# First-unit load split in two, earlier aggregate split in each chunk, and a reordered last-chunk tail across ScalarE, VectorE and TensorE

A Trainium2 kernel in raw Bass, reviewed for correctness before it was run.

## The reference

~~~python
import numpy as np
import jax
import jax.numpy as jnp
def _softmax(x, axis=-1):
    return jax.nn.softmax(x, axis=axis)
def _gelu(x):
    return jax.nn.gelu(x, approximate=True)
def _silu(x):
    return jax.nn.silu(x)
def _sigmoid(x):
    return jax.nn.sigmoid(x)
def _layernorm(x, axis=-1, eps=1e-05):
    m = jnp.mean(x, axis=axis, keepdims=True)
    v = jnp.var(x, axis=axis, keepdims=True)
    return (x - m) / jnp.sqrt(v + eps)
def _scatter_add(tgt, idx, src, axis=0):
    return tgt.at[idx].add(src)
def _segment_sum(src, seg, n):
    return jax.ops.segment_sum(src, seg, n)
kernel_name = 'mk_adj_resnorm_d1_adj_r2_91486c'
def setup_inputs(seed: int=0):
    np.random.seed(seed)
    _w = jnp.asarray
    def _rec_inputs():
        import jax
        import jax.numpy as jnp
        _gk = jax.random.key(seed)
        x = -0.0005207 + 1.001 * jax.random.normal(jax.random.fold_in(_gk, 1), (4096, 128), jnp.float32)
        _w = (1.0 + jnp.arange(4096, dtype=jnp.float32)) ** (-0.5)
        _w = _w / _w.mean()
        _pij = jnp.clip(0.000976562 * _w[:, None] * _w[None, :], 0.0, 1.0)
        _a = jax.random.uniform(jax.random.fold_in(_gk, 2), (4096, 4096)) < _pij
        _a = jnp.logical_or(_a, jnp.eye(4096, dtype=bool))
        _af = _a.astype(jnp.float32)
        _af = _af * jax.random.uniform(jax.random.fold_in(_gk, 3), (4096, 4096), jnp.float32, 0.05, 1)
        adj = _af
        return (x, adj)
    x, adj = _rec_inputs()
    def _L0_gnn_setup():
        import jax, jax.numpy as jnp
        import numpy as np
        N = 4096
        D = 128
        L = 3
        def _cxin_conv(x, a, eps, W, b):
            ax = a @ x
            h = ax + (1.0 + eps[0]) * ax
            for i in range(L):
                h = jax.nn.relu(h @ W[i].T + b[i])
            return h
        key = jax.random.key(seed)
        ks = jax.random.split(key, 8)
        s = 1.0 / np.sqrt(D)
        return {'x1': jax.random.normal(ks[0], (N, D), jnp.float32), 'x2': jax.random.normal(ks[1], (N, D), jnp.float32), 'G1': jax.random.uniform(ks[2], (N, N), jnp.float32), 'G2': jax.random.uniform(ks[3], (N, N), jnp.float32), 'eps1': jnp.zeros((1,), jnp.float32), 'eps2': jnp.zeros((1,), jnp.float32), 'W1': jax.random.normal(ks[4], (L, D, D), jnp.float32) * s, 'b1': jnp.zeros((L, D), jnp.float32), 'W2': jax.random.normal(ks[5], (L, D, D), jnp.float32) * s, 'b2': jnp.zeros((L, D), jnp.float32), 'Wm': jax.random.normal(ks[6], (D, 2 * D), jnp.float32) * (1.0 / np.sqrt(2 * D)), 'bm': jnp.zeros((D,), jnp.float32)}
    _L0_gnn_all = _L0_gnn_setup()
    _L0_gnn_in = {k: v for k, v in _L0_gnn_all.items() if k in ('x2', 'eps1', 'eps2', 'W1', 'b1', 'W2', 'b2', 'Wm', 'bm')}
    del _L0_gnn_all
    return {'x': x, 'adj': adj, 'L0_gnn_x2': _L0_gnn_in['x2'], 'L0_gnn_eps1': _L0_gnn_in['eps1'], 'L0_gnn_eps2': _L0_gnn_in['eps2'], 'L0_gnn_W1': _L0_gnn_in['W1'], 'L0_gnn_b1': _L0_gnn_in['b1'], 'L0_gnn_W2': _L0_gnn_in['W2'], 'L0_gnn_b2': _L0_gnn_in['b2'], 'L0_gnn_Wm': _L0_gnn_in['Wm'], 'L0_gnn_bm': _L0_gnn_in['bm']}
def reference(x, adj, L0_gnn_x2, L0_gnn_eps1, L0_gnn_eps2, L0_gnn_W1, L0_gnn_b1, L0_gnn_W2, L0_gnn_b2, L0_gnn_Wm, L0_gnn_bm):
    import jax
    import jax.numpy as jnp
    def _L0_gnn_ref(x1, x2, G1, G2, eps1, eps2, W1, b1, W2, b2, Wm, bm):
        import jax, jax.numpy as jnp
        import numpy as np
        N = 4096
        D = 128
        L = 3
        def _cxin_conv(x, a, eps, W, b):
            ax = a @ x
            h = ax + (1.0 + eps[0]) * ax
            for i in range(L):
                h = jax.nn.relu(h @ W[i].T + b[i])
            return h
        out1 = _cxin_conv(x1, G1, eps1, W1, b1)
        out2 = _cxin_conv(x2, G2, eps2, W2, b2)
        merged = jnp.concatenate((out1, out2), axis=1)
        return merged @ Wm.T + bm
    x = _layernorm(x + _L0_gnn_ref(x, L0_gnn_x2, adj, adj, L0_gnn_eps1, L0_gnn_eps2, L0_gnn_W1, L0_gnn_b1, L0_gnn_W2, L0_gnn_b2, L0_gnn_Wm, L0_gnn_bm), axis=-1)
    return x
_drawn_inputs = setup_inputs
def setup_inputs(seed=0):
    import zlib
    import numpy as np
    out = dict(_drawn_inputs(seed))
    spreads = {'L0_gnn_b1': (0.0, 0.1), 'L0_gnn_b2': (0.0, 0.1), 'L0_gnn_bm': (0.0, 0.1)}
    factors = {}
    for name, (base, spread) in spreads.items():
        noise = np.random.default_rng([zlib.crc32(name.encode()), seed]).standard_normal(out[name].shape)
        drawn = base * np.exp(spread * noise) if base else spread * noise
        out[name] = jnp.asarray(drawn.astype(out[name].dtype))
    for name, factor in factors.items():
        out[name] = (out[name] * factor).astype(out[name].dtype)
    return out
~~~

## The kernel before

This version passed the check below.

~~~python
from contextlib import ExitStack
import concourse.bass as bass
from concourse import mybir
ALU = mybir.AluOpType
ACT = mybir.ActivationFunctionType
F32 = mybir.dt.float32
F32R = mybir.dt.float32r
P = 128
BRANCHES = 2
LN_EPS = 1e-5
def gnn_resnorm_kernel(nc: bass.Bass, adj_tiles, x1, x2, eps, w_in_out, bias_cols, bm, out):
    CHUNKS, UNITS, _, KU, C = adj_tiles.shape
    N, D = x1.shape
    LAYERS = bias_cols.shape[2]
    KT = N // P
    GU = 2
    GROUPS = UNITS // GU
    RING = 8
    AHEAD = RING // GU
    Q = C // P
    NW = BRANCHES * LAYERS + BRANCHES
    XRING = 4
    SPLITS = LAYERS + 1
    LAST = CHUNKS - 1
    assert D == P and UNITS % RING == 0 and C * 4 == 2048
    WHOLE = slice(0, C)
    LEFT, RIGHT = slice(0, C // 2), slice(C // 2, C)
    BR0, BR1, BR1_RIGHT = range(3)
    branch = [0, 1, 1]
    x_units = [x.rearrange("(p k) d -> p k d", p=P) for x in (x1, x2)]
    rows = "(c m q) d -> c m q d"
    x_rows = x1.rearrange(rows, c=CHUNKS, q=Q)
    out_rows = out.rearrange(rows, c=CHUNKS, q=Q)
    with ExitStack() as ctx:
        def sb(name, shape, dt=F32):
            return ctx.enter_context(nc.sbuf_tensor(name, shape, dt))
        def psum(name, shape):
            return ctx.enter_context(nc.psum_tensor(name, shape, F32))
        def sem(name):
            return ctx.enter_context(nc.semaphore(name))
        def sems(name, n):
            return [sem(f"{name}{i}") for i in range(n)]
        adj_raw = sb("adj_raw", [P, RING, KU * C])
        adj_hi = sb("adj_hi", [P, RING, KU * C], F32R)
        adj_lo = sb("adj_lo", [P, RING, KU * C], F32R)
        x_raw = sb("x_raw", [P, XRING, BRANCHES, KU, D])
        x_hi = sb("x_hi", [P, BRANCHES, KT, D], F32R)
        x_lo = sb("x_lo", [P, BRANCHES, KT, D], F32R)
        w_raw = sb("w_raw", [P, NW, D])
        w_split = sb("w_split", [P, NW, 2, D], F32R)
        bias = sb("bias", [P, BRANCHES, LAYERS])
        eps_raw = sb("eps_raw", [P, BRANCHES])
        scale = sb("scale", [P, BRANCHES])
        ln_eps = sb("ln_eps", [P, 1])
        bm_rows = sb("bm_rows", [P, Q, D])
        h = sb("h", [P, BRANCHES, C])
        h_hi = sb("h_hi", [P, BRANCHES, C], F32R)
        h_lo = sb("h_lo", [P, BRANCHES, C], F32R)
        resid = sb("resid", [P, Q, D])
        y = sb("y", [P, Q, D])
        normed = sb("normed", [P, Q, D])
        stats = sb("stats", [P, Q, 6])
        mean_var = sb("mean_var", [P, Q, 2])
        std = sb("std", [P, Q])
        rstd = sb("rstd", [P, Q])
        agg = [psum(f"agg{s}", [P, C]) for s in range(3)]
        layer = [psum(f"layer{s}", [P, C]) for s in range(3)]
        merged = psum("merged", [P, Q, 2, D])
        adj_loaded = sems("adj_loaded", RING)
        adj_hi_ready = sem("adj_hi_ready")
        adj_lo_ready = sem("adj_lo_ready")
        group_done = sem("group_done")
        x_loaded = sems("x_loaded", XRING)
        x_hi_ready = sem("x_hi_ready")
        x_lo_ready = sem("x_lo_ready")
        w_loaded = sem("w_loaded")
        w_hi_ready = sem("w_hi_ready")
        w_lo_ready = sem("w_lo_ready")
        small_loaded = sem("small_loaded")
        scale_ready = sem("scale_ready")
        ln_eps_ready = sem("ln_eps_ready")
        bm_loaded = sem("bm_loaded")
        agg0_done = sem("agg0_done")
        agg1_last_done = sems("agg1_last_done", 2)
        layer_done = sems("layer_done", 3)
        h_ready = sems("h_ready", 3)
        h_hi_ready = sems("h_hi_ready", 3)
        h_lo_ready = sems("h_lo_ready", 3)
        merge_done = sem("merge_done")
        resid_loaded = sem("resid_loaded")
        resid_ready = sem("resid_ready")
        y_part_ready = sem("y_part_ready")
        y_ready = sem("y_ready")
        stats_ready = sem("stats_ready")
        mean_var_ready = sem("mean_var_ready")
        std_ready = sem("std_ready")
        rstd_ready = sem("rstd_ready")
        normed_ready = sem("normed_ready")
        stored = sem("stored")
        stored_last = sems("stored_last", 2)
        def first(c):
            return isinstance(c, int) and c == 0
        def count(s, c, per_chunk, k):
            return k if s == BR1_RIGHT else c * per_chunk + k
        def halves(c):
            if isinstance(c, int) and c == LAST:
                return [(BR0, WHOLE), (BR1, LEFT), (BR1_RIGHT, RIGHT)]
            return [(BR0, WHOLE), (BR1, WHOLE)]
        def layer_bank(c, s, l):
            return agg[s] if isinstance(c, int) and c == LAST and l % 2 else layer[s]
        block = ctx.enter_context(nc.Block())
        @block.sync
        def _(sp):
            def load_unit(c, u):
                if not (first(c) and u < RING):
                    sp.wait_ge(adj_lo_ready, c * UNITS + (u - RING + 1))
                sp.dma_start(adj_raw[:, u % RING, :],
                             adj_tiles[bass.ds(c, 1), u].rearrange("a p k i -> p (a k i)")
                             ).then_inc(adj_loaded[u % RING], 16)
            def load_x(u):
                if u >= XRING:
                    sp.wait_ge(x_lo_ready, u - XRING + 1)
                for b in range(BRANCHES):
                    sp.dma_start(x_raw[:, u % XRING, b], x_units[b][:, u * KU:(u + 1) * KU, :]
                                 ).then_inc(x_loaded[u % XRING], 16)
            for u in range(UNITS):
                load_x(u)
                load_unit(0, u)
                if u == AHEAD:
                    sp.dma_start(w_raw[:, :, :], w_in_out).then_inc(w_loaded, 16)
                    sp.dma_start(bias[:, :, :], bias_cols).then_inc(small_loaded, 16)
                    sp.dma_start(eps_raw[:, :], eps.rearrange("(a b) -> a b", a=1).to_broadcast([P, BRANCHES])
                                 ).then_inc(small_loaded, 16)
                    sp.dma_start(bm_rows[:, :, :],
                                 bm.rearrange("(a q d) -> a q d", a=1, q=1).to_broadcast([P, Q, D])
                                 ).then_inc(bm_loaded, 16)
            with sp.Fori(1, CHUNKS) as c:
                for u in range(UNITS):
                    load_unit(c, u)
            for half in range(2):
                at = slice(half * Q // 2, (half + 1) * Q // 2)
                sp.wait_ge(normed_ready, LAST * Q + at.stop)
                sp.dma_start(out_rows[LAST][:, at, :], normed[:, at, :]).then_inc(stored_last[half], 16)
            for half in range(2):
                sp.wait_ge(stored_last[half], 16)
        @block.gpsimd
        def _(pool):
            def residual(c):
                pool.dma_start(resid[:, :, :], x_rows[bass.ds(c, 1)].rearrange("a m q d -> (a m) q d")
                               ).then_inc(resid_loaded, 16)
                pool.wait_ge(resid_loaded, c * 16 + 16)
                nc.gpsimd.tensor_tensor(resid[:, :, :], resid[:, :, :], bm_rows[:, :, :],
                                        ALU.add).then_inc(resid_ready, 1)
            def store(c):
                pool.wait_ge(normed_ready, (c + 1) * Q)
                pool.dma_start(out_rows[bass.ds(c, 1)].rearrange("a m q d -> (a m) q d"), normed[:, :, :]
                               ).then_inc(stored, 16)
            pool.wait_ge(bm_loaded, 16)
            residual(0)
            with pool.Fori(1, CHUNKS) as c:
                pool.wait_ge(y_part_ready, c)
                residual(c)
                store(c - 1)
            pool.wait_ge(stored, 16 * LAST)
        @block.scalar
        def _(act):
            def split_x(u):
                act.wait_ge(x_loaded[u % XRING], 16 * BRANCHES * (u // XRING + 1))
                nc.scalar.activation(x_hi[:, :, u * KU:(u + 1) * KU, :], x_raw[:, u % XRING], ACT.Copy
                                     ).then_inc(x_hi_ready, 1)
            def split_unit(c, u):
                act.wait_ge(adj_loaded[u % RING], c * (16 * UNITS // RING) + 16 * (u // RING + 1))
                nc.scalar.activation(adj_hi[:, u % RING, :], adj_raw[:, u % RING, :], ACT.Copy
                                     ).then_inc(adj_hi_ready, 1)
            def split_group(c, g):
                if not (first(c) and g < AHEAD):
                    act.wait_ge(group_done, c * GROUPS + (g - AHEAD + 1))
                for u in range(g * GU, (g + 1) * GU):
                    if first(c):
                        split_x(u)
                    split_unit(c, u)
            def split_agg(c, s, at):
                if s == BR0:
                    act.wait_ge(agg0_done, c + 1)
                elif isinstance(c, int) and c == LAST:
                    act.wait_ge(agg1_last_done[s - BR1], 1)
                else:
                    act.wait_ge(group_done, (c + 1) * GROUPS)
                if not first(c):
                    act.wait_ge(merge_done, c)
                b = branch[s]
                nc.scalar.activation(h_hi[:, b, at], agg[s][:, at], ACT.Copy, scale=scale[:, b:b + 1]
                                     ).then_inc(h_hi_ready[s], 1)
            def relu(c, s, at, l):
                b, bank = branch[s], layer_bank(c, s, l)
                act.wait_ge(layer_done[s], count(s, c, LAYERS, l + 1))
                nc.scalar.activation(h_hi[:, b, at], bank[:, at], ACT.Relu, bias=bias[:, b, l:l + 1]
                                     ).then_inc(h_hi_ready[s], 1)
                nc.scalar.activation(h[:, b, at], bank[:, at], ACT.Relu, bias=bias[:, b, l:l + 1]
                                     ).then_inc(h_ready[s], 1)
            def deviation(tiles, stats_count):
                act.wait_ge(mean_var_ready, stats_count)
                nc.scalar.activation(std[:, tiles], mean_var[:, tiles, 1], ACT.Sqrt, bias=ln_eps[:, :]
                                     ).then_inc(std_ready, 1)
            def chunk(c):
                for g in range(GROUPS):
                    split_group(c, g)
                    if g == AHEAD - 2:
                        for s, at in halves(None):
                            split_agg(c - 1, s, at)
                    if AHEAD - 1 <= g < AHEAD - 1 + LAYERS:
                        for s, at in halves(None):
                            relu(c - 1, s, at, g - (AHEAD - 1))
                deviation(slice(0, Q), c * Q)
            act.wait_ge(ln_eps_ready, 1)
            nc.scalar.activation(std[:, 0:1], ln_eps[:, :], ACT.Sqrt)
            for g in range(GROUPS):
                split_group(0, g)
                if g == AHEAD - 1:
                    act.wait_ge(w_loaded, 16)
                    nc.scalar.activation(w_split[:, :, 0, :], w_raw[:, :, :], ACT.Copy).then_inc(w_hi_ready, 1)
            act.wait_ge(small_loaded, 32)
            act.wait_ge(scale_ready, 1)
            with act.Fori(1, LAST) as c:
                chunk(c)
            chunk(LAST)
            br0, left, right = halves(LAST)
            split_agg(LAST, *br0)
            relu(LAST, *br0, 0)
            split_agg(LAST, *left)
            relu(LAST, *br0, 1)
            relu(LAST, *left, 0)
            relu(LAST, *br0, 2)
            relu(LAST, *left, 1)
            split_agg(LAST, *right)
            relu(LAST, *left, 2)
            relu(LAST, *right, 0)
            relu(LAST, *right, 1)
            deviation(slice(0, Q // 2), LAST * Q + Q // 2)
            relu(LAST, *right, 2)
            deviation(slice(Q // 2, Q), CHUNKS * Q)
        @block.vector
        def _(dve):
            def split_x(u):
                dve.wait_ge(x_hi_ready, u + 1)
                at = slice(u * KU, (u + 1) * KU)
                nc.vector.tensor_tensor(x_lo[:, :, at, :], x_raw[:, u % XRING], x_hi[:, :, at, :].bitcast(F32),
                                        ALU.subtract).then_inc(x_lo_ready, 1)
            def split_group(c, g):
                for u in range(g * GU, (g + 1) * GU):
                    if first(c):
                        split_x(u)
                    dve.wait_ge(adj_hi_ready, c * UNITS + (u + 1))
                    nc.vector.tensor_tensor(adj_lo[:, u % RING, :], adj_raw[:, u % RING, :],
                                            adj_hi[:, u % RING, :].bitcast(F32), ALU.subtract
                                            ).then_inc(adj_lo_ready, 1)
            def split_agg(c, s, at):
                b = branch[s]
                dve.wait_ge(h_hi_ready[s], count(s, c, SPLITS, 1))
                nc.vector.scalar_tensor_tensor(h_lo[:, b, at], agg[s][:, at], scale[:, b:b + 1],
                                               h_hi[:, b, at].bitcast(F32), ALU.mult, ALU.subtract
                                               ).then_inc(h_lo_ready[s], 1)
            def split_layer(c, s, at, l):
                b = branch[s]
                dve.wait_ge(h_ready[s], count(s, c, LAYERS, l + 1))
                nc.vector.tensor_tensor(h_lo[:, b, at], h[:, b, at], h_hi[:, b, at].bitcast(F32), ALU.subtract
                                        ).then_inc(h_lo_ready[s], 1)
            def add_residual(c, tiles, n):
                dve.wait_ge(merge_done, n + 1)
                dve.wait_ge(resid_ready, c + 1)
                nc.vector.tensor_tensor(y[:, tiles, :], merged[:, tiles, 0, :], resid[:, tiles, :], ALU.add
                                        ).then_inc(y_part_ready, 1)
                dve.wait_ge(y_part_ready, n + 1)
                nc.vector.tensor_tensor(y[:, tiles, :], merged[:, tiles, 1, :], y[:, tiles, :], ALU.add
                                        ).then_inc(y_ready, 1)
            def row_stats(tiles, n):
                dve.wait_ge(y_ready, n + 1)
                for q in range(tiles.start, tiles.stop):
                    nc.vector.bn_stats(stats[:, q, :], y[:, q, :]).then_inc(stats_ready, 1)
            def aggregate_stats(tiles):
                for q in range(tiles.start, tiles.stop):
                    nc.vector.bn_aggr(mean_var[:, q, :], stats[:, q, :]).then_inc(mean_var_ready, 1)
            def normalize(c, tiles, n):
                dve.wait_ge(std_ready, n + 1)
                nc.vector.reciprocal(rstd[:, tiles], std[:, tiles]).then_inc(rstd_ready, 1)
                dve.wait_ge(rstd_ready, n + 1)
                if not first(c):
                    dve.wait_ge(stored, 16 * c)
                for q in range(tiles.start, tiles.stop):
                    nc.vector.tensor_scalar(normed[:, q, :], y[:, q, :], mean_var[:, q, 0:1], rstd[:, q:q + 1],
                                            ALU.subtract, ALU.mult).then_inc(normed_ready, 1)
            def chunk(c):
                tiles = slice(0, Q)
                for g in range(GROUPS):
                    split_group(c, g)
                    if g == AHEAD - 2:
                        for s, at in halves(None):
                            split_agg(c - 1, s, at)
                    if AHEAD - 1 <= g < AHEAD - 1 + LAYERS:
                        for s, at in halves(None):
                            split_layer(c - 1, s, at, g - (AHEAD - 1))
                    if g == GROUPS - 2:
                        add_residual(c - 1, tiles, c - 1)
                        row_stats(tiles, c - 1)
                        dve.wait_ge(stats_ready, c * Q)
                aggregate_stats(tiles)
                normalize(c - 1, tiles, c - 1)
            nc.vector.memset(ln_eps[:, :], LN_EPS).then_inc(ln_eps_ready, 1)
            for g in range(GROUPS):
                split_group(0, g)
                if g == AHEAD - 1:
                    dve.wait_ge(w_hi_ready, 1)
                    nc.vector.tensor_tensor(w_split[:, :, 1, :], w_raw[:, :, :], w_split[:, :, 0, :].bitcast(F32),
                                            ALU.subtract).then_inc(w_lo_ready, 1)
                    dve.wait_ge(small_loaded, 32)
                    nc.vector.tensor_scalar(scale[:, :], eps_raw[:, :], 1.0, 1.0, ALU.add, ALU.add
                                            ).then_inc(scale_ready, 1)
            dve.wait_ge(scale_ready, 1)
            with dve.Fori(1, LAST) as c:
                chunk(c)
            chunk(LAST)
            br0, left, right = halves(LAST)
            low, high = slice(0, Q // 2), slice(Q // 2, Q)
            split_agg(LAST, *br0)
            split_layer(LAST, *br0, 0)
            split_agg(LAST, *left)
            split_layer(LAST, *br0, 1)
            split_layer(LAST, *left, 0)
            split_layer(LAST, *br0, 2)
            split_layer(LAST, *left, 1)
            split_agg(LAST, *right)
            split_layer(LAST, *left, 2)
            split_layer(LAST, *right, 0)
            add_residual(LAST, low, LAST)
            split_layer(LAST, *right, 1)
            row_stats(low, LAST)
            dve.wait_ge(stats_ready, LAST * Q + low.stop)
            aggregate_stats(low)
            split_layer(LAST, *right, 2)
            normalize(LAST, low, LAST)
            add_residual(LAST, high, CHUNKS)
            row_stats(high, CHUNKS)
            dve.wait_ge(stats_ready, CHUNKS * Q)
            aggregate_stats(high)
            normalize(LAST, high, CHUNKS)
        @block.tensor
        def _(pe):
            def operands(b, u, k, at):
                kt = u * KU + k
                cols = slice(k * C + at.start, k * C + at.stop)
                return (kt, x_hi[:, b, kt, :], x_lo[:, b, kt, :],
                        adj_hi[:, u % RING, cols], adj_lo[:, u % RING, cols])
            def multiply(s, at, units):
                for u in units:
                    for k in range(KU):
                        kt, xh, xl, ah, al = operands(branch[s], u, k, at)
                        nc.tensor.matmul(agg[s][:, at], xh, ah, start=kt == 0, stop=False)
                        nc.tensor.matmul(agg[s][:, at], xh, al, start=False, stop=False)
                        mm = nc.tensor.matmul(agg[s][:, at], xl, ah, start=False, stop=kt == KT - 1)
                return mm
            def first_unit():
                pe.wait_ge(x_hi_ready, 1)
                pe.wait_ge(adj_hi_ready, 1)
                for b in range(BRANCHES):
                    for k in range(KU):
                        kt, xh, xl, ah, al = operands(b, 0, k, WHOLE)
                        nc.tensor.matmul(agg[b][:, :], xh, ah, start=kt == 0, stop=False)
                pe.wait_ge(x_lo_ready, 1)
                for b in range(BRANCHES):
                    for k in range(KU):
                        kt, xh, xl, ah, al = operands(b, 0, k, WHOLE)
                        nc.tensor.matmul(agg[b][:, :], xl, ah, start=False, stop=False)
                pe.wait_ge(adj_lo_ready, 1)
                for b in range(BRANCHES):
                    for k in range(KU):
                        kt, xh, xl, ah, al = operands(b, 0, k, WHOLE)
                        nc.tensor.matmul(agg[b][:, :], xh, al, start=False, stop=False)
            def group(c, g):
                pe.wait_ge(adj_lo_ready, c * UNITS + (g + 1) * GU)
                for s, at in halves(c):
                    if g == 0 and not first(c) and s != BR1_RIGHT:
                        pe.wait_ge(h_lo_ready[s], c * SPLITS - (SPLITS - 1))
                    mm = multiply(s, at, range(g * GU, (g + 1) * GU))
                    if g == GROUPS - 1 and s == BR0:
                        mm.then_inc(agg0_done, 1)
                mm.then_inc(group_done, 1)
            def run_layer(c, s, at, l):
                w = branch[s] * LAYERS + l
                w_hi, w_lo = w_split[:, w, 0, :], w_split[:, w, 1, :]
                b, bank = branch[s], layer_bank(c, s, l)
                if l == 0 or bank is not layer_bank(c, s, l - 1):
                    pe.wait_ge(h_hi_ready[s], count(s, c, SPLITS, l + 1))
                else:
                    pe.wait_ge(h_ready[s], count(s, c, LAYERS, l))
                nc.tensor.matmul(bank[:, at], w_lo, h_hi[:, b, at], start=True, stop=False)
                nc.tensor.matmul(bank[:, at], w_hi, h_hi[:, b, at], start=False, stop=False)
                pe.wait_ge(h_lo_ready[s], count(s, c, SPLITS, l + 1))
                nc.tensor.matmul(bank[:, at], w_hi, h_lo[:, b, at], start=False, stop=True
                                 ).then_inc(layer_done[s], 1)
            def merge(c, tiles, streams):
                for q in range(tiles.start, tiles.stop):
                    cols = slice(q * P, (q + 1) * P)
                    for s in streams:
                        b = branch[s]
                        w = BRANCHES * LAYERS + b
                        if q == tiles.start:
                            pe.wait_ge(h_lo_ready[s], count(s, c, SPLITS, SPLITS))
                        nc.tensor.matmul(merged[:, q, :, :], h_hi[:, b, cols], w_split[:, w, :, :],
                                         start=b == 0, stop=False)
                        mm = nc.tensor.matmul(merged[:, q, 0, :], h_lo[:, b, cols], w_split[:, w, 0, :],
                                              start=False, stop=b == BRANCHES - 1)
                mm.then_inc(merge_done, 1)
            def chunk(c, groups):
                for g in groups:
                    group(c, g)
                    if g < LAYERS:
                        for s, at in halves(None):
                            run_layer(c - 1, s, at, g)
                    if g == LAYERS:
                        if not (isinstance(c, int) and c == 1):
                            pe.wait_ge(y_ready, c - 1)
                        merge(c - 1, slice(0, Q), (BR0, BR1))
            first_unit()
            for u in range(1, UNITS - GU):
                pe.wait_ge(x_lo_ready, u + 1)
                pe.wait_ge(adj_lo_ready, u + 1)
                for s in (BR0, BR1):
                    mm = multiply(s, WHOLE, [u])
                if u % GU == GU - 1:
                    mm.then_inc(group_done, 1)
            pe.wait_ge(x_lo_ready, UNITS)
            group(0, GROUPS - 1)
            pe.wait_ge(w_lo_ready, 1)
            chunk(1, range(GROUPS))
            with pe.Fori(2, LAST) as c:
                chunk(c, range(GROUPS))
            chunk(LAST, range(GROUPS - AHEAD))
            br0, left, right = halves(LAST)
            tail = range((GROUPS - AHEAD) * GU, UNITS)
            pe.wait_ge(adj_lo_ready, CHUNKS * UNITS)
            multiply(*br0, tail).then_inc(agg0_done, 1)
            multiply(*left, tail[:RING // 2])
            run_layer(LAST, *br0, 0)
            multiply(*left, tail[RING // 2:]).then_inc(agg1_last_done[0], 1)
            multiply(*right, tail[:2])
            run_layer(LAST, *br0, 1)
            multiply(*right, tail[2:4])
            run_layer(LAST, *left, 0)
            multiply(*right, tail[4:6])
            run_layer(LAST, *br0, 2)
            run_layer(LAST, *left, 1)
            multiply(*right, tail[6:]).then_inc(agg1_last_done[1], 1)
            run_layer(LAST, *left, 2)
            run_layer(LAST, *right, 0)
            pe.wait_ge(y_ready, LAST)
            merge(LAST, slice(0, Q // 2), (BR0, BR1))
            run_layer(LAST, *right, 1)
            run_layer(LAST, *right, 2)
            merge(LAST, slice(Q // 2, Q), (BR0, BR1_RIGHT))
def kernel(x, adj, L0_gnn_x2, L0_gnn_eps1, L0_gnn_eps2, L0_gnn_W1, L0_gnn_b1, L0_gnn_W2, L0_gnn_b2,
           L0_gnn_Wm, L0_gnn_bm):
    import numpy as np
    import concourse.bacc as bacc
    from concourse.bass_utils import run_bass_kernel_spmd
    N, D = x.shape
    C, KU = 512, 2
    chunks, q, units = N // C, C // P, N // (P * KU)
    adj_tiles = np.asarray(adj).reshape(chunks, P, q, P, units, KU).transpose(0, 4, 3, 5, 2, 1)
    adj_tiles = adj_tiles.reshape(chunks, units, P, KU, C)
    w_layers = np.concatenate([np.asarray(L0_gnn_W1), np.asarray(L0_gnn_W2)]).transpose(2, 0, 1)
    w_merge = np.asarray(L0_gnn_Wm).reshape(D, 2, D).transpose(2, 1, 0)
    arrays = {
        "adj_tiles": adj_tiles,
        "x1": np.asarray(x),
        "x2": np.asarray(L0_gnn_x2),
        "eps": np.concatenate([np.asarray(L0_gnn_eps1), np.asarray(L0_gnn_eps2)]),
        "w_in_out": np.concatenate([w_layers, w_merge], axis=1),
        "bias_cols": np.stack([np.asarray(L0_gnn_b1), np.asarray(L0_gnn_b2)]).transpose(2, 0, 1),
        "bm": np.asarray(L0_gnn_bm),
    }
    arrays = {name: np.ascontiguousarray(a) for name, a in arrays.items()}
    nc = bacc.Bacc("TRN2", target_bir_lowering=False, num_devices=1)
    args = [nc.dram_tensor(name, a.shape, mybir.dt.from_np(a.dtype), kind="ExternalInput").ap()
            for name, a in arrays.items()]
    args.append(nc.dram_tensor("out", (N, D), F32, kind="ExternalOutput").ap())
    gnn_resnorm_kernel(nc, *args)
    return run_bass_kernel_spmd(nc, [arrays], core_ids=[0]).results[0]["out"]
~~~

## The change

The change aims to shorten the start, the chunk boundaries and the end of the kernel. The first adjacency unit is loaded and rounded in two halves, so TensorE can begin on `k == 0` before the rest has arrived. The aggregate of the previous chunk is split one group earlier, so `agg` is free sooner for the next chunk. In the last chunk TensorE takes units as they become ready, and the right-half layers go ahead of the layer-norm work, whose normalisation moves to the end.

~~~diff
--- before.py
+++ after.py
@@ -66,8 +66,10 @@
         agg = [psum(f"agg{s}", [P, C]) for s in range(3)]
         layer = [psum(f"layer{s}", [P, C]) for s in range(3)]
         merged = psum("merged", [P, Q, 2, D])
         adj_loaded = sems("adj_loaded", RING)
+        adj_first_loaded = sem("adj_first_loaded")
+        adj_first_hi = sem("adj_first_hi")
         adj_hi_ready = sem("adj_hi_ready")
         adj_lo_ready = sem("adj_lo_ready")
         group_done = sem("group_done")
         x_loaded = sems("x_loaded", XRING)
@@ -113,8 +115,13 @@
         def _(sp):
             def load_unit(c, u):
                 if not (first(c) and u < RING):
                     sp.wait_ge(adj_lo_ready, c * UNITS + (u - RING + 1))
+                if first(c) and u == 0:
+                    sp.dma_start(adj_raw[:, 0, 0:C], adj_tiles[0, 0, :, 0, :]).then_inc(adj_first_loaded, 16)
+                    sp.dma_start(adj_raw[:, 0, C:], adj_tiles[0, 0, :, 1:, :].rearrange("p k i -> p (k i)")
+                                 ).then_inc(adj_loaded[0], 16)
+                    return
                 sp.dma_start(adj_raw[:, u % RING, :],
                              adj_tiles[bass.ds(c, 1), u].rearrange("a p k i -> p (a k i)")
                              ).then_inc(adj_loaded[u % RING], 16)
             def load_x(u):
@@ -168,10 +175,15 @@
                 act.wait_ge(x_loaded[u % XRING], 16 * BRANCHES * (u // XRING + 1))
                 nc.scalar.activation(x_hi[:, :, u * KU:(u + 1) * KU, :], x_raw[:, u % XRING], ACT.Copy
                                      ).then_inc(x_hi_ready, 1)
             def split_unit(c, u):
+                start = 0
+                if first(c) and u == 0:
+                    act.wait_ge(adj_first_loaded, 16)
+                    nc.scalar.activation(adj_hi[:, 0, 0:C], adj_raw[:, 0, 0:C], ACT.Copy).then_inc(adj_first_hi, 1)
+                    start = C
                 act.wait_ge(adj_loaded[u % RING], c * (16 * UNITS // RING) + 16 * (u // RING + 1))
-                nc.scalar.activation(adj_hi[:, u % RING, :], adj_raw[:, u % RING, :], ACT.Copy
+                nc.scalar.activation(adj_hi[:, u % RING, start:], adj_raw[:, u % RING, start:], ACT.Copy
                                      ).then_inc(adj_hi_ready, 1)
             def split_group(c, g):
                 if not (first(c) and g < AHEAD):
                     act.wait_ge(group_done, c * GROUPS + (g - AHEAD + 1))
@@ -204,9 +216,9 @@
                                      ).then_inc(std_ready, 1)
             def chunk(c):
                 for g in range(GROUPS):
                     split_group(c, g)
-                    if g == AHEAD - 2:
+                    if g == AHEAD - 3:
                         for s, at in halves(None):
                             split_agg(c - 1, s, at)
                     if AHEAD - 1 <= g < AHEAD - 1 + LAYERS:
                         for s, at in halves(None):
@@ -235,10 +247,10 @@
             split_agg(LAST, *right)
             relu(LAST, *left, 2)
             relu(LAST, *right, 0)
             relu(LAST, *right, 1)
+            relu(LAST, *right, 2)
             deviation(slice(0, Q // 2), LAST * Q + Q // 2)
-            relu(LAST, *right, 2)
             deviation(slice(Q // 2, Q), CHUNKS * Q)
         @block.vector
         def _(dve):
             def split_x(u):
@@ -292,9 +304,9 @@
             def chunk(c):
                 tiles = slice(0, Q)
                 for g in range(GROUPS):
                     split_group(c, g)
-                    if g == AHEAD - 2:
+                    if g == AHEAD - 3:
                         for s, at in halves(None):
                             split_agg(c - 1, s, at)
                     if AHEAD - 1 <= g < AHEAD - 1 + LAYERS:
                         for s, at in halves(None):
@@ -330,19 +342,19 @@
             split_layer(LAST, *left, 1)
             split_agg(LAST, *right)
             split_layer(LAST, *left, 2)
             split_layer(LAST, *right, 0)
+            split_layer(LAST, *right, 1)
             add_residual(LAST, low, LAST)
-            split_layer(LAST, *right, 1)
+            split_layer(LAST, *right, 2)
             row_stats(low, LAST)
             dve.wait_ge(stats_ready, LAST * Q + low.stop)
             aggregate_stats(low)
-            split_layer(LAST, *right, 2)
-            normalize(LAST, low, LAST)
             add_residual(LAST, high, CHUNKS)
             row_stats(high, CHUNKS)
             dve.wait_ge(stats_ready, CHUNKS * Q)
             aggregate_stats(high)
+            normalize(LAST, low, LAST)
             normalize(LAST, high, CHUNKS)
         @block.tensor
         def _(pe):
             def operands(b, u, k, at):
@@ -359,11 +371,11 @@
                         mm = nc.tensor.matmul(agg[s][:, at], xl, ah, start=False, stop=kt == KT - 1)
                 return mm
             def first_unit():
                 pe.wait_ge(x_hi_ready, 1)
-                pe.wait_ge(adj_hi_ready, 1)
-                for b in range(BRANCHES):
-                    for k in range(KU):
+                for k in range(KU):
+                    pe.wait_ge(*((adj_first_hi, 1) if k == 0 else (adj_hi_ready, 1)))
+                    for b in range(BRANCHES):
                         kt, xh, xl, ah, al = operands(b, 0, k, WHOLE)
                         nc.tensor.matmul(agg[b][:, :], xh, ah, start=kt == 0, stop=False)
                 pe.wait_ge(x_lo_ready, 1)
                 for b in range(BRANCHES):
@@ -436,26 +448,28 @@
                 chunk(c, range(GROUPS))
             chunk(LAST, range(GROUPS - AHEAD))
             br0, left, right = halves(LAST)
             tail = range((GROUPS - AHEAD) * GU, UNITS)
-            pe.wait_ge(adj_lo_ready, CHUNKS * UNITS)
-            multiply(*br0, tail).then_inc(agg0_done, 1)
-            multiply(*left, tail[:RING // 2])
+            for u in tail:
+                pe.wait_ge(adj_lo_ready, LAST * UNITS + u + 1)
+                mm = multiply(*br0, [u])
+            mm.then_inc(agg0_done, 1)
+            multiply(*left, tail[:4])
             run_layer(LAST, *br0, 0)
-            multiply(*left, tail[RING // 2:]).then_inc(agg1_last_done[0], 1)
+            multiply(*left, tail[4:]).then_inc(agg1_last_done[0], 1)
+            run_layer(LAST, *br0, 1)
             multiply(*right, tail[:2])
-            run_layer(LAST, *br0, 1)
+            run_layer(LAST, *left, 0)
             multiply(*right, tail[2:4])
-            run_layer(LAST, *left, 0)
+            run_layer(LAST, *br0, 2)
             multiply(*right, tail[4:6])
-            run_layer(LAST, *br0, 2)
             run_layer(LAST, *left, 1)
             multiply(*right, tail[6:]).then_inc(agg1_last_done[1], 1)
             run_layer(LAST, *left, 2)
             run_layer(LAST, *right, 0)
+            run_layer(LAST, *right, 1)
             pe.wait_ge(y_ready, LAST)
             merge(LAST, slice(0, Q // 2), (BR0, BR1))
-            run_layer(LAST, *right, 1)
             run_layer(LAST, *right, 2)
             merge(LAST, slice(Q // 2, Q), (BR0, BR1_RIGHT))
 def kernel(x, adj, L0_gnn_x2, L0_gnn_eps1, L0_gnn_eps2, L0_gnn_W1, L0_gnn_b1, L0_gnn_W2, L0_gnn_b2,
            L0_gnn_Wm, L0_gnn_bm):
~~~

## The check

The check is the build for the chip, then a run in the instruction-level simulator with its race detector on. The run must end, and the outputs must be finite and agree with the reference within bounds. The ways it can end:

A. it passes
B. a data race: two accesses to the same memory (SBUF, PSUM or DRAM) that nothing orders, a PSUM bank conflict among them
C. a semaphore race: a wait that different increments can meet, or an increment or clear that is not ordered with a wait and can change what the wait sees
D. deadlock or hang: instructions wait on each other for ever, whether the build finds the cycle, the simulator stops, or the run times out
E. NaN or inf turns up in an output or on the way
F. wrong values: finite, but they differ from the reference by more than the check allows
G. a read of memory that was never written or still holds another tile's data, or an access out of bounds
H. the build refuses the kernel: no space, an operand or instruction that the hardware rules do not allow, or a check of the builder such as low-precision accumulation
I. the chip stops the program with an error

## The review, before the run

Constants: CHUNKS 8, UNITS 16, GROUPS 8, RING 8, AHEAD 4, LAYERS 3, SPLITS 4, Q 4, LAST 7.

**First unit.**
- The two DMAs write disjoint bytes of `adj_raw[:, 0]`, on `adj_first_loaded` and `adj_loaded[0]`. The latter still gains 16, so later waits on it keep their counts.
- ScalarE waits for each half before rounding it. TensorE waits on `adj_first_hi` for k=0 and `adj_hi_ready` for k=1.
- `start=kt == 0` still comes first in each of the banks `agg[0]` and `agg[1]`, although the loops are swapped.
- VectorE reads both halves after only `adj_hi_ready >= 1`. That rests on ScalarE completing in order. The passing version relies on the same thing: `split_layer` waits on `h_ready` yet reads `h_hi`, which an earlier activation wrote.
- Unit 8 reloads slot 0 after `adj_lo_ready >= 1`, which follows both DMAs through ScalarE and VectorE.
- Both DMA shapes are [128, 512]. `adj_tiles[0, 0, :, 1:, :]` has a k dimension of one and merges cleanly.

**Aggregate split at g == 1.**
- ScalarE now blocks on `group_done >= 8c` after units 0–3 of chunk c. Group (c-1, 7) needs only `adj_lo_ready >= 16c`, all of which was produced before chunk c, so there is no cycle.
- TensorE's group (c, 0) needs units 0–1 and `h_lo_ready >= 4c-3`. Both engines moved the split together, so this is supplied.
- `h_hi` and `h_lo` reuse is still guarded by `merge_done >= c-1`. That merge runs at g=3 of TensorE's chunk c-1.
- `layer` reuse is ordered through `h_hi_ready`, because the previous relus precede the split on ScalarE.

**TensorE tail.**
- Waits run from 121 to 128 for units 8–15. The last covers every later `left` and `right` multiply.
- `agg0_done` reaches 8 on the final BR0 matmul.
- Layer 1 of BR0 overwrites `agg[0]`. Layer 0 has already waited on `h_lo_ready[0] >= 29`, so VectorE's read of that bank is finished.
- The left and right aggregates use separate banks, `agg[1]` and `agg[2]`. A `start` for left layer 1 therefore cannot clear the right accumulation.
- PSUM holds 3 + 3 + 2 banks. `merged` low and high lie in different banks, so `add_residual` on low does not meet the high merge.

**Tail order for deadlock.**
- Right layer 1 on TensorE needs relu right 0 and VectorE's right 0. Both precede anything that waits on the merge.
- Merge low needs `h_lo_ready[0]` and `h_lo_ready[1]` at 32, from br0 layer 2 and left layer 2; both come earlier.
- VectorE then waits `merge_done >= 8`. Right layer 2 needs only right 1, which is already split.
- ScalarE's relu right 2 precedes `deviation` for low, and VectorE's right 2 precedes the low statistics. The order matches on all three engines.
- Merge high needs `h_lo_ready[2] >= 4`: one aggregate and three layers.

**Layer norm.**
- `mean_var_ready` is 28 before the tail, 30 after low and 32 after high. The waits are 30 and 32.
- `std_ready` reaches 8, then 9, and the waits are 8 and 9. `rstd_ready`, `y_part_ready` and `y_ready` follow the same counts.
- New overlap: ScalarE reads `mean_var[:, 0:2, 1]` while VectorE writes `mean_var[:, 2:4, :]`. The read touches bytes 4–7 and 12–15 and the write touches 16–31.
- ScalarE writes `std[:, 2:4]` while VectorE reads `std[:, 0:2]`, which is also disjoint.
- Normalising low still follows its own statistics through `std_ready`. Its `normed` writes wait for `stored >= 112`.
- SP stores at `normed_ready` 30 and 32, in the order that VectorE produces them.

**Numerics.** The products are the same; only the order of four first-unit partial sums changes. About 54 semaphores are used, and no new tile is added.

**Least trusted place.** The new layer-norm overlap in `mean_var`, and VectorE's indirect ordering on the first half of `adj_hi`. Disjoint byte ranges close the first, and ScalarE's completion order closes the second.

Chances: A 92%, B 3%, C 1%, D 2%, E 0.3%, F 0.7%, G 0.3%, H 0.5%, I 0.2%.

Forecast: A.

## The result

The version passed the check.

## Which parts matter

Each of these was run through the same check:

- the change without its part at lines 172 to 208 (from `act.wait_ge(adj_loaded[u % RING], c * (16 * UNITS // RING) + 16 * (u /`) of the kernel before: deadlocked ("DeadlockException: Deadlock detected! / simulate(): machine quiescent with 41 timeline(s) still parked — deadlock: /   core 0 I-106: parked on SemWait { wait: SyncWait { sync_type: semaphore, id: 118, ant_name: Some("x_lo_ready"), wait_mode: sem_ge_imm, wait_value: Some(9), wait_reg: None }, receive_overhead_ns: 0 }")
- the change without its part at lines 440 to 457 (from `pe.wait_ge(adj_lo_ready, CHUNKS * UNITS)`) of the kernel before: passed the check

## Why

**First unit.** Each half has its own load semaphore. The first DMA raises `adj_first_loaded` and the second raises `adj_loaded[0]`. ScalarE waits for each before rounding that half, and TensorE reads k=0 behind `adj_first_hi` and k=1 behind `adj_hi_ready`. `start=kt == 0` still comes first in each bank.

The run without the part at lines 172 to 208 decides that the raise of `adj_first_hi` in the new ScalarE code is needed. That part holds the only increment of `adj_first_hi`, while TensorE's wait for it in `first_unit` stays.

In code order, the printed wait `x_lo_ready` >= 9 fits SP at `load_x(12)`, since 12 - 4 + 1 = 9. TensorE also waits for 9, at u = 8, but only behind `first_unit`.

- The ninth `x_lo_ready` comes from VectorE's `split_x(8)`, which needs ScalarE's `split_x(8)`.
- That call stands in `split_group(0, 4)`, behind `act.wait_ge(group_done, ...)` for 1.
- The first `group_done` is raised by TensorE at u = 1, after `first_unit`.
- `first_unit` waits for `adj_first_hi`, which nobody raises.

So SP waits for VectorE, VectorE for ScalarE, ScalarE for TensorE, and TensorE for an increment that was removed. Only one of the 41 parked timelines is printed, so the rest of the chain comes from the code.

A nearby slip would be to put both half loads on `adj_loaded[0]`. Unit 0 would then give 32, which already meets ScalarE's wait for unit 8 in the same slot (not run).

**Aggregate split at g == 1.** ScalarE and VectorE both moved it. ScalarE waits for `group_done` >= 8c after four units of chunk c. TensorE's remaining groups of chunk c-1 need nothing that ScalarE or VectorE does later in chunk c. TensorE's group (c, 0) needs `h_lo_ready` >= 4c-3, which this split supplies.

The split must stay ahead of `split_group(c, 4)`. That call waits for `group_done` >= 8c+1, the end of group (c, 0), so a split placed after it would close a cycle (not run).

**Last-chunk order.** ScalarE now has `relu(LAST, *right, 2)` before the low `deviation`, and VectorE has `split_layer(LAST, *right, 2)` before the low `row_stats`. VectorE's move needs ScalarE's.

With the old ScalarE order, `deviation` would wait for `mean_var_ready` >= 30 ahead of the relu. VectorE would wait for that relu's `h_ready[2]` before the `bn_aggr` calls that raise the count. Each would wait for the other (not run).

TensorE's tail is different. The run without its part at lines 440 to 457 passed, so neither its new order nor its waits unit by unit are needed to pass the check. With the old order, the low merge stands behind `y_ready` >= 7 and `h_lo_ready[0]` and `h_lo_ready[1]` at 32, all of which VectorE gives before it waits for right layer 1. Right layer 1 follows, and VectorE's wait for it is met.

**Layer norm.** VectorE now aggregates the high rows, writing bytes 16–31 of `mean_var`, while ScalarE may read the low variances at bytes 4–7 and 12–15. The two are disjoint. `normalize(LAST, low, LAST)` waits for `std_ready` >= 8 and the high one for 9. SP stores at `normed_ready` 30 and 32, the order in which VectorE produces them.

**Not settled.** Neither run isolates the split of the load, the g == 1 move or the VectorE tail. The first run stopped in chunk 0, so it says nothing of the g == 1 move that may lie in the same part. No timing is shown.

## On a chip

VectorE's read of both halves of `adj_hi[:, 0]` is ordered against the first ScalarE copy only by `adj_hi_ready` on the second. The Trainium skill's page "PSUM — Partial Sum Buffer" says that ScalarE's queue is strict FIFO and that engine-attached updates fire on completion, but shows no measurement of one increment covering an earlier ScalarE write to SBUF. Nothing shown settles whether rounding to float32r on the chip matches the simulator.

## The review in hindsight

The forecast was right. The deciding step was to match the last-chunk order across engines: "ScalarE's relu right 2 precedes `deviation` for low, and VectorE's right 2 precedes the low statistics." It also paired each half of the first unit with its own semaphores, and the deadlocked run shows what a missing increment of one of them, `adj_first_hi`, does.

"The order matches on all three engines" is stronger than required. With TensorE's old tail the check still passed, so the new ScalarE and VectorE orders did not need TensorE's new one.

One statement is loose, without harm: "only the order of four first-unit partial sums changes". Exchanging the `b` and `k` loops changes the order between banks, while each bank `agg[b]` still receives k=0 and then k=1. The sum in each bank is therefore formed in the same order as before.

## What to carry to other kernels

When a load is split for an early start, follow every new semaphore from its wait to its increment on the other engine: here, leaving out the ScalarE code that raises it stopped the whole pipeline, and the printed wait was on another semaphore, several links away. When work is reordered on several engines, write down for each pair which wait stands ahead of which increment. Some moves need another engine's move beside them, while others, like the TensorE tail here, can be undone and still pass.
